# A change to a kernel

A Trainium2 kernel in raw Bass. Each change is traced through the code before it is run; then its result is given, and at the end why.

## The kernel

This version passes the check below. Parts that the changes do not touch are left out, as marked.

~~~python
from contextlib import ExitStack
import concourse.bass as bass
from concourse import mybir
F32 = mybir.dt.float32
F32R = mybir.dt.float32r
BF16 = mybir.dt.bfloat16
I32 = mybir.dt.int32
U8 = mybir.dt.uint8
ALU = mybir.AluOpType
ACT = mybir.ActivationFunctionType
AX = mybir.AxisListType
P = 128
H0, HD0 = 16, 16
H1, HD1 = 8, 32
GH = 4
G0, G1 = H0 // GH, H1 // GH
NG = G0 + G1
HM, PD, NS = 8, 64, 128
DI = HM * PD
TAPS = 4
MASKED = -(2.0 ** 100)
PADDED = -(2.0 ** 120)
EPS = 1e-5
ATANH = [1.0 / n for n in (17, 15, 13, 11, 9, 7, 5, 3)]
def xattn_mamba(nc, x, xt, ctxt, mask, maskt, mask1, wq0, bq0, wk0, bk0, wv0, bv0, wo0, bo0, ln_g, ln_b,
                norm_w, w_in, conv_w, conv_b, dt_bias, a_log, d_skip, gnorm_w, w_out, ca_w, ca_b,
                wq1, wk1, wv1, wo1, out):
    B, T, D = x.shape
    S = ctxt.shape[2]
    QT = T // P
    DT = D // P
    KT = -(-S // P)
    SP = KT * P
    LAST = S - (KT - 1) * P
    SE = S + S % 2
    CHUNKS = [(c, min(512, SE - c)) for c in range(0, SE, 512)]
    KCH = [(c, min(512, S - c)) for c in range(0, S, 512)]
    NC = len(CHUNKS)
    VW = HD0 + 1
    VROW = H0 * VW + 32 - VW
    RAW = GH * QT * NC + 1
    NPJ0 = DT + NC + KT + NC
    NPJ = 2 * NPJ0
    NPIECE = QT * NC + KT + 1
    NCH = 2 * DI // P // 2 + 2
    XT = DI // P
    DCONST = 22
    LEAD = 1
    NLOAD = 26
    SPN = 7 + len(ATANH) + 2
    CORDER = [XT, XT + 1] + list(range(XT))
    with ExitStack() as ctx:
        def sb(name, shape, dt):
            return ctx.enter_context(nc.sbuf_tensor(name, shape, dt))
        def sem(name):
            return ctx.enter_context(nc.semaphore(name))
# ... lines 57 to 83 left out
        after = sb("after", [P, P], F32)
# ... lines 85 to 88 left out
        KS = [sb(f"KS{i}", [P, GH, SP], F32R) for i in range(2)]
        QS = [sb(f"QS{i}", [P, GH, T], F32R) for i in range(2)]
# ... lines 91 to 106 left out
        def at(name, shape, dt):
            n = 1
            for s in shape[1:]:
                n *= s
            off = place[0]
            place[0] += -(-n * (2 if dt is BF16 else 4) // 32) * 32
            return nc.alloc_sbuf_tensor_at(name, shape, dt, offset=off)
        PR = at("PR", [P, 2, GH, T], F32)
# ... lines 115 to 117 left out
        ctxn = at("ctxn", [P, G0, T], F32)
        rs = at("rs", [P, T], F32)
        top_attention = place[0]
        xt_s = ctxn[:, 0:DT, :]
        place[0] = base
        xc = at("xc", [P, NCH, T], F32)
        zs = at("zs", [P, XT, T], F32)
# ... lines 125 to 136 left out
        GM = at("GM", [P, P], F32)
# ... lines 138 to 148 left out
        zsrc = nc.dram_tensor("const_rows", (34, GH * T), F32, kind="Internal").ap()
        ps = ctx.enter_context(nc.psum_tensor("ps", [P, 8, 512], F32))
# ... lines 151 to 155 left out
        s_ctx = sem("s_ctx")
        s_xt = sem("s_xt")
        s_x = sem("s_x")
        s_stage = [sem(f"s_stage{i}") for i in range(2)]
        s_conv = sem("s_conv")
# ... lines 161 to 163 left out
        s_projfree = sem("s_projfree")
        s_kst = [sem(f"s_kst{i}") for i in range(2)]
        s_qst = [sem(f"s_qst{i}") for i in range(2)]
        s_mload = [sem(f"s_mload{i}") for i in range(2)]
# ... lines 168 to 173 left out
        s_s = sem("s_s")
        s_p = sem("s_p")
        s_pv = sem("s_pv")
        s_ctxn = sem("s_ctxn")
        s_sum = sem("s_sum")
        s_rs = sem("s_rs")
        s_norm = sem("s_norm")
        s_o = sem("s_o")
        s_xb = sem("s_xb")
        s_y = sem("s_y")
# ... lines 184 to 222 left out
        s_yp = sem("s_yp")
# ... lines 224 to 244 left out
        f = lambda a: a.bitcast(F32)
        def alone(eng):
            eng.nop(nofuse=True)
        PJ = []
        for layer in range(2):
            q = [(layer, "q", i) for i in range(DT)]
            k = [[(layer, "k", (i, c)) for c in range(NC)] for i in range(DT)]
            v = [(layer, "v", i) for i in range(KT)]
            PJ += q + k[0] + v + k[1] if layer == 0 else k[0] + v + k[1] + q
        pj_index = {item: n for n, item in enumerate(PJ)}
        hi_index = {}
        for item in PJ:
            if item[1] != "v":
                hi_index[item] = len(hi_index)
        NHI = len(hi_index)
        FRONT = PJ[:DT + NC + KT]
        MID = PJ[DT + NC + KT:NPJ0]
        SECOND = PJ[NPJ0:NPJ - DT]
        LASTQ = PJ[NPJ - DT:]
        pj_bank = {}
        for n, item in enumerate(FRONT):
            pj_bank[item] = n % 4
        for item in MID:
            pj_bank[item] = 7
        for n, item in enumerate(SECOND):
            pj_bank[item] = 6 + n % 2
        for n, item in enumerate(LASTQ):
# ... lines 272 to 274 left out
        for item in PJ:
            pj_before[item] = last_in.get((item in FRONT, pj_bank[item]))
            last_in[(item in FRONT, pj_bank[item])] = item
        KCUM = [G0 * 16, 2 * G0 * 16, 2 * G0 * 16 + 48]
        QCUM = [80, 160, 224]
        KPER, QPER, MPER = KCUM[-1], QCUM[-1], 96
        PIECES = [(0, i, c, n) for i in range(QT) for c, n in KCH]
        PIECES += [(1, i, 0, T) for i in range(KT - 1)] + [(1, KT - 1, 0, T // 2), (1, KT - 1, T // 2, T // 2)]
        assert len(PIECES) == NPIECE and NPIECE % 2 == 0
        HALF = NPIECE // 2
        def piece_dram(b, piece):
            kind, i, c, n = piece
            if kind == 0:
                return mask[b, i * P:(i + 1) * P, c:c + n], P, n
            rows = P if i < KT - 1 else LAST
            return maskt[b, i * P:i * P + rows, c:c + n], rows, n
        def raw_after(step):
            n = RAW - 1
            lo, hi = 1, KT - 2
            if step < lo or step > hi:
                return range(0)
            w = hi - lo + 1
            return range(n * (step - lo) // w, n * (step - lo + 1) // w)
        VEARLY = 4
        block = ctx.enter_context(nc.Block())
        @block.sync
        def _(sp):
# ... lines 302 to 346 left out
            def load_pieces(b, bnext, lo, hi, first):
                for n in range(lo, hi):
                    src, rows, w = piece_dram(bnext, PIECES[n])
                    if not first or n >= 2:
                        sp.wait_ge(s_conv, n - 1 if first else (b + 1) * NPIECE + n - 1)
                        alone(sp)
                    sp.dma_start(stage[0:rows, n % 2, 0:w], src).then_inc(s_stage[n % 2], 16)
            def load_ctx(bnext):
                sp.dma_start(ctxs[:, :, :], ctxt[bnext].rearrange("(k p) n -> p k n", p=P)).then_inc(s_ctx, 16)
            def load_xt(bnext):
                sp.dma_start(xt_s, xt[bnext].rearrange("(k p) n -> p k n", p=P)).then_inc(s_xt, 16)
            def stack_k(gi):
                slot, dst = gi % 2, KS[gi % 2]
                if gi < G0:
                    p0 = 64 * (gi % 2)
                    for n, part in enumerate((0, 1, 0, 1)):
                        sp.dma_start(f(dst[16 * n:16 * n + 16, :, 0:S]),
                                     f(khl[p0:p0 + 64, part, 0:S])).then_inc(s_kst[slot], 16)
                else:
                    for n, part in enumerate((0, 1, 0)):
                        sp.dma_start(f(dst[32 * n:32 * n + 32, :, 0:S]),
                                     f(khl[:, part, 0:S])).then_inc(s_kst[slot], 16)
            def stack_q(gi):
                slot, dst = gi % 2, QS[gi % 2]
                if gi < G0:
                    p0 = 64 * (gi % 2)
                    for n, part in enumerate((0, 0, 1, 1)):
                        sp.dma_start(f(dst[16 * n:16 * n + 16, :, :]),
                                     f(qhl[p0:p0 + 64, gi // 2, part, :])).then_inc(s_qst[slot], 16)
                    sp.dma_start(f(dst[64:97, :, :]), zsrc[0:33, :].rearrange("p (h t) -> p h t", h=GH))\
                        .then_inc(s_qst[slot], 16)
                else:
                    for n, part in enumerate((0, 0, 1)):
                        sp.dma_start(f(dst[32 * n:32 * n + 32, :, :]),
                                     f(qhl[:, gi - G0, part, :])).then_inc(s_qst[slot], 16)
                    sp.dma_start(f(dst[96:97, :, :]), zsrc[33:34, :].rearrange("p (h t) -> p h t", h=GH))\
                        .then_inc(s_qst[slot], 16)
            def maxima_row(b, gi):
                sp.wait_ge(s_mrow, b * NG + gi + 1)
                alone(sp)
                for part in range(2):
                    sp.dma_start(f(QS[gi % 2][97 + part:98 + part, :, :]),
                                 f(mrow[gi % 2][16 * part:16 * part + 16, :])).then_inc(s_mload[gi % 2], 16)
            for first in (*s_kst, *s_qst, *s_mload, s_out):
                sp.nop(nofuse=True).then_inc(first, LEAD)
            load_ctx(0)
            load_xt(0)
            load_pieces(None, 0, 0, NPIECE, True)
            with sp.Fori(0, B) as b:
                bn = (b + 1) % B
                sp.wait_ge(s_out, LEAD + b * 16 * QT)
                alone(sp)
                sp.dma_start(xres[:, :, :], x[b].rearrange("(i p) d -> p i d", p=P)).then_inc(s_x, 16)
                sp.wait_ge(s_pv, LEAD + b * NG * KT)
                alone(sp)
                sp.wait_ge(s_projfree, b * NPJ + pj_index[(0, "k", (0, NC - 1))] + 1)
                alone(sp)
                for gi in range(2):
                    stack_k(gi)
                    stack_q(gi)
                maxima_row(b, 0)
                maxima_row(b, 1)
                for gi in range(2, G0):
                    sp.wait_ge(s_pv, LEAD + b * NG * KT + (gi - 1) * KT)
                    alone(sp)
                    sp.wait_ge(s_projfree, b * NPJ + pj_index[(0, "k", (1, NC - 1))] + 1)
                    alone(sp)
                    stack_k(gi)
                    stack_q(gi)
                    maxima_row(b, gi)
                for g in range(G1):
                    gi = G0 + g
                    sp.wait_ge(s_pv, LEAD + b * NG * KT + (gi - 1) * KT)
                    alone(sp)
                    sp.wait_ge(s_projfree, b * NPJ + pj_index[(1, "k", (g, NC - 1))] + 1)
                    alone(sp)
                    stack_k(gi)
                load_ctx(bn)
                sp.wait_ge(s_projfree, b * NPJ + NPJ)
                alone(sp)
                for g in range(G1):
                    stack_q(G0 + g)
                maxima_row(b, G0)
                load_pieces(b, bn, 0, HALF, False)
                maxima_row(b, G0 + 1)
                load_pieces(b, bn, HALF, NPIECE, False)
                for i in range(QT):
                    sp.wait_ge(s_fin, LEAD + b * QT + i + 1)
                    alone(sp)
                    sp.dma_start(out[b, i * P:(i + 1) * P, :], xres[:, i, :]).then_inc(s_out, 16)
                load_xt(bn)
            sp.wait_ge(s_out, LEAD + B * QT * 16)
            sp.wait_ge(s_ctx, (B + 1) * 16)
            sp.wait_ge(s_xt, (B + 1) * 16)
        @block.gpsimd
        def _(pool):
            nc.gpsimd.memset(wo0_s[:, :, :], 0.0).then_inc(s_const, 1)
            nc.gpsimd.memset(ident[:, :], 0.0).then_inc(s_const, 1)
# ... lines 445 to 455 left out
            nc.gpsimd.affine_select(out=pv, in_=pv, compare_op=ALU.not_equal, fill=1.0, base=-HD0,
                                    pattern=[[-32, GH], [0, 32]], channel_multiplier=1).then_inc(s_const, 1)
            def convert(n, count):
                kind, i, c, w = PIECES[n]
                rows = P if kind == 0 or i < KT - 1 else LAST
                dst = maskq[:, i, c:c + w] if kind == 0 else maskk[0:rows, i, c:c + w]
                pool.wait_ge(s_stage[n % 2], count)
                alone(pool)
                nc.gpsimd.tensor_scalar(dst, stage[0:rows, n % 2, 0:w], 0.0, MASKED, ALU.is_equal, ALU.mult)\
                    .then_inc(s_conv, 1)
            def pad_masks():
                nc.gpsimd.memset(maskq[:, :, S:SE], PADDED)
                nc.gpsimd.memset(maskk[:, KT - 1, :], PADDED).then_inc(s_vfix, 1)
# ... lines 469 to 473 left out
            with pool.Fori(0, B) as b:
                pool.wait_ge(s_pv, LEAD + b * NG * KT)
                alone(pool)
                nc.gpsimd.memset(v0[:, :, 0:H0 * VW].rearrange("p k (h c) -> p k h c", c=VW)[:, :, :, HD0:VW], 1.0)
# ... lines 478 to 551 left out
        def _(pe):
# ... lines 553 to 556 left out
            def project(b, item):
                layer, kind, i = item
                n, bank = pj_index[item], pj_bank[item]
                if pj_before[item] is not None:
                    pe.wait_ge(s_projfree, b * NPJ + pj_index[pj_before[item]] + 1)
                for k in range(DT):
                    if kind == "q":
                        o = ps[:, bank, 0:T]
                        l = (wq0_s, wq1_s)[layer][:, k, i * P:(i + 1) * P]
                        r = (xt_s, xn)[layer][:, k, :]
                    elif kind == "k":
                        c, w = KCH[i[1]]
                        o = ps[:, bank, 0:w]
                        l = (wk0_s, wk1_s)[layer][:, k, i[0] * P:(i[0] + 1) * P]
                        r = ctxs[:, k, c:c + w]
                    else:
                        rows = P if i < KT - 1 else LAST
                        o = ps[0:rows, bank, 0:D]
                        l = ctxs[:, k, i * P:i * P + rows]
                        r = (wv0_s, wv1_s)[layer][:, k, :]
                    mm = pe.matmul(o, l, r, start=(k == 0), stop=(k == DT - 1))
                mm.then_inc(s_proj, 1)
            def raw_scores(b, gi, k):
                idx = gi * RAW + k
                if k == 0:
                    pe.wait_ge(s_kst[gi % 2], LEAD + b * KPER + KCUM[gi // 2])
                    pe.wait_ge(s_qst[gi % 2], LEAD + b * QPER + QCUM[gi // 2])
                pe.wait_ge(s_rawfree, LEAD + b * NG * RAW + max(idx - 1, 0))
                h, i, c = k // (QT * NC), k // NC % QT, k % NC
                c0, w = CHUNKS[c]
                rows = 97 if gi >= G0 else 96
                pe.matmul(ps[:, 4 + idx % 2, 0:w], QS[gi % 2][0:rows, h, i * P:(i + 1) * P],
                          KS[gi % 2][0:rows, h, c0:c0 + w], start=True, stop=True).then_inc(s_raw, 1)
            def turn_maxima(b, gi):
                idx = gi * RAW + RAW - 1
                pe.wait_ge(s_rawfree, LEAD + b * NG * RAW + idx - 1)
                pe.wait_ge(s_nm, b * NG + gi + 1)
                pe.transpose(ps[0:32, 4 + idx % 2, 0:P], f(nm[:, :]), ident[:, :]).then_inc(s_raw, 1)
            def scores(b, gi, t):
                for half in range(2):
                    n = (gi * KT + t) * 2 + half
                    if n >= 2:
                        pe.wait_ge(s_p, b * 2 * NG * KT + n - 1)
                    for e in range(2):
                        h = 2 * half + e
                        o = ps[:, 2 * half + e, :]
                        mm = pe.matmul(o, KS[gi % 2][0:99, h, t * P:(t + 1) * P], QS[gi % 2][0:99, h, :],
                                       start=True, stop=(gi >= G0))
                        if gi < G0:
                            mm = pe.matmul(o, identb[:, :], maskk[:, t, :], start=False, stop=True)
                    mm.then_inc(s_s, 1)
            def times_v(b, gi, t):
                if t == 0:
                    if gi == G0:
                        pe.wait_ge(s_projfree, b * NPJ + NPJ)
                    else:
                        pe.wait_ge(s_ctxn, LEAD + b * NG + gi)
                    if gi > G0:
                        pe.wait_ge(s_rs, b * NG + gi)
                pe.wait_ge(s_p, b * 2 * NG * KT + (gi * KT + t + 1) * 2)
                for j in range(GH):
                    if gi < G0:
                        h = gi * GH + j
                        l = v0[:, t, h * VW:h * VW + 32]
                    else:
                        h = (gi - G0) * GH + j
                        l = v1[:, t, h * HD1:(h + 1) * HD1]
                    mm = pe.matmul(ps[32 * j:32 * j + 32, 6, :], l, PR[:, t % 2, j, :],
                                   start=(t == 0), stop=(t == KT - 1), tile_position=(0, 32 * j))
                if gi >= G0:
                    for j in range(GH):
                        mm = pe.matmul(ps[32 * j:32 * j + 32, 7, :], ones[:, 0:32], PR[:, t % 2, j, :],
                                       start=(t == 0), stop=(t == KT - 1), tile_position=(0, 32 * j))
                mm.then_inc(s_pv, 1)
            def spread_sums(b, g):
                pe.wait_ge(s_ctxn, LEAD + b * NG + g + 1)
                pe.wait_ge(s_projfree, b * NPJ + NPJ0)
                if g > 0:
                    pe.wait_ge(s_rs, b * NG + g)
                pe.matmul(ps[:, 7, :], pick[:, :], ctxn[:, g, :], start=True, stop=True).then_inc(s_sum, 1)
            def group(b, gi, follow):
                for t in range(KT + 1):
                    if t == 0:
                        pe.wait_ge(s_mload[gi % 2], LEAD + b * MPER + 32 * (gi // 2 + 1))
                    if t < KT:
                        scores(b, gi, t)
                    if t == 2 and 0 < gi < G0:
                        spread_sums(b, gi - 1)
                    if follow:
                        for k in raw_after(t):
                            raw_scores(b, gi + 1, k)
                        if t == KT - 1:
                            turn_maxima(b, gi + 1)
                    if t >= 1:
                        times_v(b, gi, t - 1)
            for first in (s_pv, s_yp):
                pe.nop(nofuse=True).then_inc(first, LEAD)
            with pe.Fori(0, B) as b:
                pe.wait_ge(s_xt, 16 * (b + 1))
                pe.wait_ge(s_ctx, 16 * (b + 1))
                pe.wait_ge(s_fin, LEAD + b * QT)
                for item in FRONT[:DT + NC + VEARLY]:
                    project(b, item)
                rest = FRONT[DT + NC + VEARLY:]
                for k in range(RAW - 1):
                    raw_scores(b, 0, k)
                    if k % 4 == 3 and rest:
                        project(b, rest.pop(0))
                turn_maxima(b, 0)
                pe.wait_ge(s_conv, (b + 1) * NPIECE)
                pe.wait_ge(s_projfree, b * NPJ + len(FRONT))
                pe.wait_ge(s_vfix, 2 + 2 * b)
                for g in range(G0):
                    group(b, g, g + 1 < G0)
                    if g == 0:
                        for item in MID:
                            project(b, item)
                spread_sums(b, G0 - 1)
                pe.wait_ge(s_norm, LEAD + b * NG + G0)
                for i in range(QT):
                    for g in range(G0):
# ... lines 678 to 682 left out
                def fill(n, items):
                    for _ in range(min(n, len(items))):
                        project(b, items.pop(0))
                pe.wait_ge(s_rs, b * NG + G0)
                fill(8, second)
                pe.wait_ge(s_y, QT * (b + 1))
# ... lines 689 to 718 left out
                for c in range(QT):
# ... lines 720 to 760 left out
                    for h in range(HM):
# ... lines 762 to 765 left out
                        if c > 0:
                            mm = pe.matmul(o, Hst[:, h * PD:(h + 1) * PD], Ce[:, h, :], start=False, stop=True,
                                           tile_position=(0, 64 * e))
                    mm.then_inc(s_yp, 1)
                    if c < QT - 1:
                        pe.wait_ge(s_dx2, b * (QT - 1) + c + 1)
                        pe.wait_ge(s_btok, b * (QT - 1) + c + 1)
                        if c > 0:
                            pe.wait_ge(s_h, LEAD + b * (QT - 1) + c)
                        pe.matmul(ps[:, 3, :], btok[:, :], dx2[:, :], start=True, stop=True).then_inc(s_hp, 1)
                fill(len(second), second)
                fill(len(late), late)
# ... lines 778 to 794 left out
                pe.wait_ge(s_xn1, DT * (b + 1))
                for item in LASTQ:
                    project(b, item)
                for k in range(RAW - 1):
                    raw_scores(b, G0, k)
                turn_maxima(b, G0)
                for g in range(G1):
                    group(b, G0 + g, g + 1 < G1)
                pe.wait_ge(s_norm, LEAD + b * NG + NG)
                for i in range(QT):
                    for g in range(G1):
# ... lines 806 to 809 left out
        def _(act):
            act.wait_ge(s_w, 16 * (NLOAD + GH))
            nc.scalar.activation(a_c, a_c, ACT.Exp).then_inc(s_aconst, 1)
            act.wait_ge(s_dconst, DCONST)
            def high_part(b, item):
                layer, kind, i = item
                bank = pj_bank[item]
                if kind == "q":
                    for slot in range(2):
                        act.wait_ge(s_qst[slot], LEAD + b * QPER + (QCUM[1] if layer else 0))
                    dst, src = qhl[:, i, 0, :], ps[:, bank, 0:T]
                    bias, scale = (bq_c[:, i:i + 1], 1.0) if layer == 0 else (0.0, keep1_c)
                else:
                    if layer == 0:
                        for slot in range(2):
                            act.wait_ge(s_kst[slot], LEAD + b * KPER + (KCUM[0] if i[0] else 0))
                    elif i[0] == 0:
                        for slot in range(2):
                            act.wait_ge(s_kst[slot], LEAD + b * KPER + KCUM[1])
                    else:
                        act.wait_ge(s_kst[0], LEAD + b * KPER + KCUM[2])
                    c, w = KCH[i[1]]
                    dst, src = khl[:, 0, c:c + w], ps[:, bank, 0:w]
                    bias, scale = (bk_c[:, i[0]:i[0] + 1], 1.0) if layer == 0 else (0.0, 1.0)
                act.wait_ge(s_proj, b * NPJ + pj_index[item] + 1)
                nc.scalar.activation(dst, src, ACT.Identity, bias=bias, scale=scale).then_inc(s_hi, 1)
            def exponentials(b, gi):
                scale = (HD0 if gi < G0 else HD1) ** -0.5
                for t in range(KT):
                    act.wait_ge(s_pv, LEAD + b * NG * KT + max(gi * KT + t - 1, 0))
                    for half in range(2):
                        act.wait_ge(s_s, b * 2 * NG * KT + (gi * KT + t) * 2 + half + 1)
                        nc.scalar.activation(PR[:, t % 2, 2 * half:2 * half + 2, :], ps[:, 2 * half:2 * half + 2, :],
                                             ACT.Exp, scale=scale).then_inc(s_p, 1)
                act.wait_ge(s_pv, LEAD + b * NG * KT + (gi + 1) * KT)
                if gi == G0:
                    pass
                g = gi if gi < G0 else gi - G0
                nc.scalar.activation(ctxn[:, g, :], ps[:, 6, :], ACT.Copy).then_inc(s_ctxn, 1)
            act.nop(nofuse=True).then_inc(s_ctxn, LEAD)
            with act.Fori(0, B) as b:
                for item in FRONT:
                    if item[1] != "v":
                        high_part(b, item)
                for gi in range(G0):
                    exponentials(b, gi)
                    if gi == 0:
                        for item in MID:
                            high_part(b, item)
                for item in SECOND[:NC]:
                    high_part(b, item)
                act.wait_ge(s_xst, b + 1)
                for k in range(DT):
                    nc.scalar.activation(xn[:, k, :], ps[:, k, :], ACT.Copy, scale=nw_c[:, k:k + 1]).then_inc(s_xn, 1)
                def copy_raw(n):
                    bank = (3 + n) % 4
                    act.wait_ge(s_in, b * (1 + NCH + XT) + 2 + n)
                    if n < 2:
                        act.wait_ge(s_pad, b + 1)
                    else:
                        act.wait_ge(s_conv4, b * NCH + n - 1)
                    nc.scalar.activation(rawc[:, n % 2, TAPS - 1:TAPS - 1 + T], ps[:, bank, :], ACT.Copy)\
                        .then_inc(s_rawcp, 1)
# ... lines 873 to 894 left out
                def square(c):
                    act.wait_ge(s_g, b * QT + c + 1)
                    cs = slice(c * P, (c + 1) * P)
                    nc.scalar.activation(zs[:, :, cs], yt[:, :, cs], ACT.Square).then_inc(s_g2, 1)
                for c in range(QT):
                    nb = b * QT + c
                    act.wait_ge(s_D, nb + 1)
                    act.wait_ge(s_yp, LEAD + nb)
                    nc.scalar.activation(Ld[:, :, :].rearrange("p h t -> p (h t)"),
                                         ps[:, 4:6, :].rearrange("p a n -> p (a n)"), ACT.Exp).then_inc(s_Ld, 1)
                    if c < QT - 1:
                        act.wait_ge(s_bt, b * (QT - 1) + c + 1)
                        if c > 0:
                            act.wait_ge(s_hp, b * (QT - 1) + c)
                        nc.scalar.activation(btok[:, :], ps[:, 3, 0:P], ACT.Copy).then_inc(s_btok, 1)
                    if c > 0:
                        act.wait_ge(s_cum, b * (QT - 1) + c)
# ... lines 912 to 921 left out
                                         scale=caw_c[:, k:k + 1]).then_inc(s_xn1, 1)
                for item in LASTQ:
                    high_part(b, item)
                for g in range(G1):
                    exponentials(b, G0 + g)
        @block.vector
        def _(dve):
            nconst = [0]
            def const(ins):
                ins.then_inc(s_dconst, 1)
                nconst[0] += 1
# ... lines 933 to 936 left out
            const(nc.vector.memset(vbuf[:, :], 0.0))
            dve.wait_ge(s_w, 16 * (NLOAD + GH))
            dve.wait_ge(s_const, 9)
            const(nc.vector.tensor_copy(identb[:, :], ident[:, :]))
# ... lines 941 to 955 left out
            dve.wait_ge(s_dconst, DCONST)
            def take(b, item):
                layer, kind, i = item
                n, bank = pj_index[item], pj_bank[item]
                if kind == "v":
                    dve.wait_ge(s_proj, b * NPJ + n + 1)
                    rows = P if i < KT - 1 else LAST
                    if layer == 0:
                        nc.vector.tensor_tensor(
                            v0[0:rows, i, 0:H0 * VW].rearrange("p (h c) -> p h c", c=VW)[:, :, 0:HD0],
                            ps[0:rows, bank, 0:D].rearrange("p (h c) -> p h c", c=HD0),
                            bv_s[0:rows, :].rearrange("p (h c) -> p h c", c=HD0), ALU.add).then_inc(s_projfree, 1)
                    else:
                        nc.vector.tensor_copy(v1[0:rows, i, :], ps[0:rows, bank, 0:D]).then_inc(s_projfree, 1)
                    return
                dve.wait_ge(s_hi, b * NHI + hi_index[item] + 1)
                if kind == "q":
                    hi, lo, src = qhl[:, i, 0, :], qhl[:, i, 1, :], ps[:, bank, 0:T]
                    scalar, op = (bq_c[:, i:i + 1], ALU.add) if layer == 0 else (keep1_c, ALU.mult)
                else:
                    c, w = KCH[i[1]]
                    hi, lo, src = khl[:, 0, c:c + w], khl[:, 1, c:c + w], ps[:, bank, 0:w]
                    scalar, op = (bk_c[:, i[0]:i[0] + 1], ALU.add) if layer == 0 else (1.0, ALU.mult)
                nc.vector.scalar_tensor_tensor(out=lo, in0=src, scalar=scalar, in1=f(hi), op0=op,
                                               op1=ALU.subtract).then_inc(s_projfree, 1)
            def raw_max(b, gi, k):
                idx = gi * RAW + k
                h, i, c = k // (QT * NC), k // NC % QT, k % NC
                c0, w = CHUNKS[c]
                dve.wait_ge(s_raw, b * NG * RAW + idx + 1)
                src, dst = ps[:, 4 + idx % 2, 0:w], mx[:, c, h * QT + i:h * QT + i + 1]
                if gi < G0:
                    alone(dve)
                    nc.vector.tensor_tensor_reduce(src, src, maskq[:, i, c0:c0 + w], 1.0, -3.0e38,
                                                   ALU.add, ALU.max, dst).then_inc(s_rawfree, 1)
                else:
                    nc.vector.tensor_reduce(dst, src, AX.X, ALU.max).then_inc(s_rawfree, 1)
            def maxima(b, gi):
                n = b * NG + gi + 1
                dve.wait_ge(s_rawfree, LEAD + b * NG * RAW + gi * RAW + RAW - 1)
                nc.vector.tensor_reduce(mxr[:, :], mx[:, :, :].rearrange("p c n -> p n c"), AX.X, ALU.max)\
                    .then_inc(s_mx, 1)
                dve.wait_ge(s_mx, n)
                nc.vector.tensor_scalar(nm[:, 0:16], mxr[:, :], -1.0, None, ALU.mult).then_inc(s_mhi, 1)
                dve.wait_ge(s_mhi, n)
                nc.vector.scalar_tensor_tensor(out=nm[:, 16:32], in0=mxr[:, :], scalar=-1.0, in1=f(nm[:, 0:16]),
                                               op0=ALU.mult, op1=ALU.subtract).then_inc(s_nm, 1)
            def maxima_rows(b, gi):
                idx = gi * RAW + RAW - 1
                dve.wait_ge(s_raw, b * NG * RAW + idx + 1)
                if gi >= 2:
                    dve.wait_ge(s_mload[gi % 2], LEAD + b * MPER + 32 * (gi // 2))
                else:
                    dve.wait_ge(s_mload[gi % 2], LEAD + b * MPER)
                nc.vector.tensor_copy(mrow[gi % 2][:, :], ps[0:32, 4 + idx % 2, 0:P]).then_inc(s_mrow, 1)
                dve.wait_ge(s_mrow, b * NG + gi + 1)
                nc.vector.memset(small[:, 1:2], 0.0).then_inc(s_rawfree, 1)
            def divide(b, gi):
                n = b * NG + gi + 1
                if gi < G0:
                    dve.wait_ge(s_sum, b * G0 + gi + 1)
                else:
                    dve.wait_ge(s_pv, LEAD + b * NG * KT + (gi + 1) * KT)
                    dve.wait_ge(s_ctxn, LEAD + n)
                dve.wait_ge(s_norm, LEAD + n - 1)
                nc.vector.reciprocal(rs[:, :], ps[:, 7, :]).then_inc(s_rs, 1)
                dve.wait_ge(s_rs, n)
                g = gi if gi < G0 else gi - G0
                nc.vector.tensor_tensor(ctxn[:, g, :], ctxn[:, g, :], rs[:, :], ALU.mult).then_inc(s_norm, 1)
            def group(b, gi, follow):
                for t in range(KT + 1):
                    if t == 0 and gi > G0:
                        divide(b, gi - 1)
                    if t == 2 and 0 < gi < G0:
                        divide(b, gi - 1)
                    if follow:
                        for k in raw_after(t):
                            raw_max(b, gi + 1, k)
                        if t == KT - 1:
                            maxima(b, gi + 1)
                            maxima_rows(b, gi + 1)
            for first in (s_rawfree, s_norm, s_h, s_fin):
                dve.nop(nofuse=True).then_inc(first, LEAD)
            with dve.Fori(0, B) as b:
                for item in FRONT[:DT + NC + VEARLY]:
                    take(b, item)
                dve.wait_ge(s_conv, (b + 1) * NPIECE)
                rest = FRONT[DT + NC + VEARLY:]
                for k in range(RAW - 1):
                    raw_max(b, 0, k)
                    if k % 4 == 3 and rest:
                        take(b, rest.pop(0))
                maxima(b, 0)
                maxima_rows(b, 0)
                for g in range(G0):
                    group(b, g, g + 1 < G0)
                    if g == 0:
                        for item in MID:
                            take(b, item)
                divide(b, G0 - 1)
                second = list(SECOND[:NC + KT])
                late = list(SECOND[NC + KT:])
                def fill(n, items):
                    for _ in range(min(n, len(items))):
                        take(b, items.pop(0))
# ... lines 1061 to 1092 left out
                def step(ins):
                    done[0] += 1
                    ins.then_inc(s_sp, 1)
                    dve.wait_ge(s_sp, b * SPN + done[0])
# ... lines 1097 to 1135 left out
                def gate_conv(n):
                    dve.wait_ge(s_th, b * NCH + n + 1)
                    nc.vector.scalar_tensor_tensor(out=xc[:, CORDER[n], :], in0=th[:, n % 2, :], scalar=1.0,
                                                   in1=xc[:, CORDER[n], :], op0=ALU.add, op1=ALU.mult)\
                        .then_inc(s_xc, 1)
# ... lines 1141 to 1203 left out
                                            ALU.subtract, ALU.mult).then_inc(s_xs1, 1)
                for item in LASTQ:
                    take(b, item)
                for k in range(RAW - 1):
                    raw_max(b, G0, k)
                maxima(b, G0)
                maxima_rows(b, G0)
                for g in range(G1):
                    group(b, G0 + g, g + 1 < G1)
                divide(b, NG - 1)
                for i in range(QT):
                    dve.wait_ge(s_o, b * 2 * QT + QT + i + 1)
                    nc.vector.tensor_tensor(xres[:, i, :], ps[:, i, 0:D], xres[:, i, :], ALU.add).then_inc(s_fin, 1)
def _by_channel(a, head_width, np):
    n = a.shape[-1]
    a = a.reshape(a.shape[:-1] + (n // (GH * head_width), GH, head_width))
    return np.ascontiguousarray(np.swapaxes(a, -1, -2).reshape(a.shape[:-3] + (n,)))
def kernel(**inputs):
# ... lines 1222 to 1246 left out
    args = [nc.dram_tensor(f"in_{k}", a.shape, mybir.dt.from_np(a.dtype), kind="ExternalInput").ap()
            for k, a in laid.items()]
    out = nc.dram_tensor("out_0", x.shape, mybir.dt.from_np(x.dtype), kind="ExternalOutput").ap()
# ... lines 1250 to 1252 left out
~~~

## The check

Each version is built for the chip and then run in the instruction-level simulator with its race detector on. The run must end, and the outputs must be finite and agree with the reference within bounds. A version can fail by a data race, a semaphore race, a deadlock, NaN or inf, wrong values, a read of memory that it has not written, or a refusal by the build. The simulator fills memory that was never written with NaN and refuses most reads of bytes that still belong to an earlier tile.

## Change 1, to the kernel above

~~~diff
--- before.py
+++ after.py
@@ -33,8 +33,10 @@
     SP = KT * P
     LAST = S - (KT - 1) * P
     SE = S + S % 2
-    CHUNKS = [(c, min(512, SE - c)) for c in range(0, SE, 512)]
-    KCH = [(c, min(512, S - c)) for c in range(0, S, 512)]
+    NCHUNK = -(-SE // 512)
+    CW = -(-SE // (2 * NCHUNK)) * 2
+    CHUNKS = [(c, min(CW, SE - c)) for c in range(0, SE, CW)]
+    KCH = [(c, min(CW, S - c)) for c in range(0, S, CW)]
     NC = len(CHUNKS)
     VW = HD0 + 1
     VROW = H0 * VW + 32 - VW
@@ -118,7 +120,7 @@
         ctxn = at("ctxn", [P, G0, T], F32)
         rs = at("rs", [P, T], F32)
         top_attention = place[0]
-        xt_s = ctxn[:, 0:DT, :]
+        xt_s = ctxn[:, G1:G1 + DT, :]
         place[0] = base
         xc = at("xc", [P, NCH, T], F32)
         zs = at("zs", [P, XT, T], F32)
@@ -177,6 +179,7 @@
         s_ctxn = sem("s_ctxn")
         s_sum = sem("s_sum")
         s_rs = sem("s_rs")
+        s_scopy = sem("s_scopy")
         s_norm = sem("s_norm")
         s_o = sem("s_o")
         s_xb = sem("s_xb")
@@ -250,22 +253,28 @@
             q = [(layer, "q", i) for i in range(DT)]
             k = [[(layer, "k", (i, c)) for c in range(NC)] for i in range(DT)]
             v = [(layer, "v", i) for i in range(KT)]
-            PJ += q + k[0] + v + k[1] if layer == 0 else k[0] + v + k[1] + q
+            if layer == 0:
+                steps = [[item] for item in v]
+                for c, item in enumerate(k[1]):
+                    steps[KT - 1 - 2 * (NC - c)].append(item)
+                FRONT = q + k[0]
+                PJ += FRONT + [item for s in steps for item in s]
+            else:
+                PJ += k[0] + v + k[1] + q
         pj_index = {item: n for n, item in enumerate(PJ)}
         hi_index = {}
         for item in PJ:
             if item[1] != "v":
                 hi_index[item] = len(hi_index)
         NHI = len(hi_index)
-        FRONT = PJ[:DT + NC + KT]
-        MID = PJ[DT + NC + KT:NPJ0]
         SECOND = PJ[NPJ0:NPJ - DT]
         LASTQ = PJ[NPJ - DT:]
         pj_bank = {}
         for n, item in enumerate(FRONT):
             pj_bank[item] = n % 4
-        for item in MID:
-            pj_bank[item] = 7
+        for s in steps:
+            for item in s:
+                pj_bank[item] = 7
         for n, item in enumerate(SECOND):
             pj_bank[item] = 6 + n % 2
         for n, item in enumerate(LASTQ):
@@ -282,20 +291,22 @@
         PIECES += [(1, i, 0, T) for i in range(KT - 1)] + [(1, KT - 1, 0, T // 2), (1, KT - 1, T // 2, T // 2)]
         assert len(PIECES) == NPIECE and NPIECE % 2 == 0
         HALF = NPIECE // 2
+        PIECE1, PIECE2 = QT * NC + 4, NPIECE - 8
         def piece_dram(b, piece):
             kind, i, c, n = piece
             if kind == 0:
                 return mask[b, i * P:(i + 1) * P, c:c + n], P, n
             rows = P if i < KT - 1 else LAST
             return maskt[b, i * P:i * P + rows, c:c + n], rows, n
-        def raw_after(step):
+        SLOTS = 6
+        def raw_after(step, slot):
             n = RAW - 1
-            lo, hi = 1, KT - 2
+            lo, hi = 1, KT - 3
             if step < lo or step > hi:
                 return range(0)
-            w = hi - lo + 1
-            return range(n * (step - lo) // w, n * (step - lo + 1) // w)
-        VEARLY = 4
+            w, at_slot = (hi - lo + 1) * SLOTS, (step - lo) * SLOTS + slot
+            return range(n * at_slot // w, n * (at_slot + 1) // w)
+        FEVERY = (RAW - 1) // (len(FRONT) + 1)
         block = ctx.enter_context(nc.Block())
         @block.sync
         def _(sp):
@@ -392,6 +403,10 @@
             load_ctx(0)
             load_xt(0)
             load_pieces(None, 0, 0, NPIECE, True)
+            sp.wait_ge(s_projfree, len(FRONT))
+            stack_k(0)
+            stack_q(0)
+            maxima_row(0, 0)
             with sp.Fori(0, B) as b:
                 bn = (b + 1) % B
                 sp.wait_ge(s_out, LEAD + b * 16 * QT)
@@ -399,12 +414,8 @@
                 sp.dma_start(xres[:, :, :], x[b].rearrange("(i p) d -> p i d", p=P)).then_inc(s_x, 16)
                 sp.wait_ge(s_pv, LEAD + b * NG * KT)
                 alone(sp)
-                sp.wait_ge(s_projfree, b * NPJ + pj_index[(0, "k", (0, NC - 1))] + 1)
-                alone(sp)
-                for gi in range(2):
-                    stack_k(gi)
-                    stack_q(gi)
-                maxima_row(b, 0)
+                stack_k(1)
+                stack_q(1)
                 maxima_row(b, 1)
                 for gi in range(2, G0):
                     sp.wait_ge(s_pv, LEAD + b * NG * KT + (gi - 1) * KT)
@@ -424,20 +435,29 @@
                 load_ctx(bn)
                 sp.wait_ge(s_projfree, b * NPJ + NPJ)
                 alone(sp)
+                load_xt(bn)
                 for g in range(G1):
                     stack_q(G0 + g)
+                load_pieces(b, bn, 0, PIECE1, False)
                 maxima_row(b, G0)
-                load_pieces(b, bn, 0, HALF, False)
+                load_pieces(b, bn, PIECE1, PIECE2, False)
                 maxima_row(b, G0 + 1)
-                load_pieces(b, bn, HALF, NPIECE, False)
+                sp.wait_ge(s_pv, LEAD + b * NG * KT + (G0 + 1) * KT)
+                alone(sp)
+                sp.wait_ge(s_projfree, (b + 1) * NPJ + len(FRONT))
+                alone(sp)
+                stack_k(0)
+                stack_q(0)
+                load_pieces(b, bn, PIECE2, NPIECE, False)
+                maxima_row(b + 1, 0)
                 for i in range(QT):
                     sp.wait_ge(s_fin, LEAD + b * QT + i + 1)
                     alone(sp)
                     sp.dma_start(out[b, i * P:(i + 1) * P, :], xres[:, i, :]).then_inc(s_out, 16)
-                load_xt(bn)
             sp.wait_ge(s_out, LEAD + B * QT * 16)
             sp.wait_ge(s_ctx, (B + 1) * 16)
             sp.wait_ge(s_xt, (B + 1) * 16)
+            sp.wait_ge(s_mload[0], LEAD + B * MPER + 32)
         @block.gpsimd
         def _(pool):
             nc.gpsimd.memset(wo0_s[:, :, :], 0.0).then_inc(s_const, 1)
@@ -592,7 +612,7 @@
                 pe.wait_ge(s_rawfree, LEAD + b * NG * RAW + idx - 1)
                 pe.wait_ge(s_nm, b * NG + gi + 1)
                 pe.transpose(ps[0:32, 4 + idx % 2, 0:P], f(nm[:, :]), ident[:, :]).then_inc(s_raw, 1)
-            def scores(b, gi, t):
+            def scores(b, gi, t, between):
                 for half in range(2):
                     n = (gi * KT + t) * 2 + half
                     if n >= 2:
@@ -604,15 +624,22 @@
                                        start=True, stop=(gi >= G0))
                         if gi < G0:
                             mm = pe.matmul(o, identb[:, :], maskk[:, t, :], start=False, stop=True)
-                    mm.then_inc(s_s, 1)
-            def times_v(b, gi, t):
+                        if e == 1:
+                            mm.then_inc(s_s, 1)
+                        if gi < G0:
+                            between(t, h)
+                        elif h % 2 == 1:
+                            between(t, h // 2)
+            def times_v(b, gi, t, between):
                 if t == 0:
                     if gi == G0:
                         pe.wait_ge(s_projfree, b * NPJ + NPJ)
                     else:
                         pe.wait_ge(s_ctxn, LEAD + b * NG + gi)
                     if gi > G0:
-                        pe.wait_ge(s_rs, b * NG + gi)
+                        pe.wait_ge(s_scopy, b * G1 + gi - G0)
+                if gi == 0:
+                    pe.wait_ge(s_projfree, b * NPJ + pj_index[steps[t][0]] + 1)
                 pe.wait_ge(s_p, b * 2 * NG * KT + (gi * KT + t + 1) * 2)
                 for j in range(GH):
                     if gi < G0:
@@ -624,10 +651,14 @@
                     mm = pe.matmul(ps[32 * j:32 * j + 32, 6, :], l, PR[:, t % 2, j, :],
                                    start=(t == 0), stop=(t == KT - 1), tile_position=(0, 32 * j))
                 if gi >= G0:
+                    between(t + 1, 2)
+                    between(t + 1, 3)
                     for j in range(GH):
                         mm = pe.matmul(ps[32 * j:32 * j + 32, 7, :], ones[:, 0:32], PR[:, t % 2, j, :],
                                        start=(t == 0), stop=(t == KT - 1), tile_position=(0, 32 * j))
                 mm.then_inc(s_pv, 1)
+                between(t + 1, 4)
+                between(t + 1, 5)
             def spread_sums(b, g):
                 pe.wait_ge(s_ctxn, LEAD + b * NG + g + 1)
                 pe.wait_ge(s_projfree, b * NPJ + NPJ0)
@@ -635,42 +666,47 @@
                     pe.wait_ge(s_rs, b * NG + g)
                 pe.matmul(ps[:, 7, :], pick[:, :], ctxn[:, g, :], start=True, stop=True).then_inc(s_sum, 1)
             def group(b, gi, follow):
+                def between(t, slot):
+                    if follow:
+                        for k in raw_after(t, slot):
+                            raw_scores(*follow, k)
                 for t in range(KT + 1):
+                    if t == 0 and 0 < gi < G0:
+                        spread_sums(b, gi - 1)
                     if t == 0:
                         pe.wait_ge(s_mload[gi % 2], LEAD + b * MPER + 32 * (gi // 2 + 1))
                     if t < KT:
-                        scores(b, gi, t)
-                    if t == 2 and 0 < gi < G0:
-                        spread_sums(b, gi - 1)
-                    if follow:
-                        for k in raw_after(t):
-                            raw_scores(b, gi + 1, k)
-                        if t == KT - 1:
-                            turn_maxima(b, gi + 1)
+                        scores(b, gi, t, between)
+                    if gi == 0 and t < KT:
+                        project(b, steps[t][0])
                     if t >= 1:
-                        times_v(b, gi, t - 1)
-            for first in (s_pv, s_yp):
-                pe.nop(nofuse=True).then_inc(first, LEAD)
+                        times_v(b, gi, t - 1, between)
+                    if gi == 0 and t < KT:
+                        for item in steps[t][1:]:
+                            project(b, item)
+                    if follow and t == KT - 2:
+                        turn_maxima(*follow)
+            def pass1_alone(b, gi, bf):
+                front = list(FRONT)
+                for k in range(RAW - 1):
+                    raw_scores(b, gi, k)
+                    if bf is not None and k % FEVERY == FEVERY - 1 and front:
+                        if len(front) == len(FRONT):
+                            pe.wait_ge(s_xt, 16 * (bf + 1))
+                            pe.wait_ge(s_ctx, 16 * (bf + 1))
+                        project(bf, front.pop(0))
+                turn_maxima(b, gi)
+            pe.wait_ge(s_xt, 16)
+            pe.wait_ge(s_ctx, 16)
+            for item in FRONT:
+                project(0, item)
+            pass1_alone(0, 0, None)
             with pe.Fori(0, B) as b:
-                pe.wait_ge(s_xt, 16 * (b + 1))
-                pe.wait_ge(s_ctx, 16 * (b + 1))
                 pe.wait_ge(s_fin, LEAD + b * QT)
-                for item in FRONT[:DT + NC + VEARLY]:
-                    project(b, item)
-                rest = FRONT[DT + NC + VEARLY:]
-                for k in range(RAW - 1):
-                    raw_scores(b, 0, k)
-                    if k % 4 == 3 and rest:
-                        project(b, rest.pop(0))
-                turn_maxima(b, 0)
                 pe.wait_ge(s_conv, (b + 1) * NPIECE)
-                pe.wait_ge(s_projfree, b * NPJ + len(FRONT))
                 pe.wait_ge(s_vfix, 2 + 2 * b)
                 for g in range(G0):
-                    group(b, g, g + 1 < G0)
-                    if g == 0:
-                        for item in MID:
-                            project(b, item)
+                    group(b, g, (b, g + 1) if g + 1 < G0 else None)
                 spread_sums(b, G0 - 1)
                 pe.wait_ge(s_norm, LEAD + b * NG + G0)
                 for i in range(QT):
@@ -795,11 +831,10 @@
                 pe.wait_ge(s_xn1, DT * (b + 1))
                 for item in LASTQ:
                     project(b, item)
-                for k in range(RAW - 1):
-                    raw_scores(b, G0, k)
-                turn_maxima(b, G0)
+                pass1_alone(b, G0, b + 1)
+                pe.wait_ge(s_projfree, (b + 1) * NPJ + len(FRONT))
                 for g in range(G1):
-                    group(b, G0 + g, g + 1 < G1)
+                    group(b, G0 + g, (b, G0 + g + 1) if g + 1 < G1 else (b + 1, 0))
                 pe.wait_ge(s_norm, LEAD + b * NG + NG)
                 for i in range(QT):
                     for g in range(G1):
@@ -841,21 +876,21 @@
                         act.wait_ge(s_s, b * 2 * NG * KT + (gi * KT + t) * 2 + half + 1)
                         nc.scalar.activation(PR[:, t % 2, 2 * half:2 * half + 2, :], ps[:, 2 * half:2 * half + 2, :],
                                              ACT.Exp, scale=scale).then_inc(s_p, 1)
+                    if gi == 0:
+                        for item in steps[t][1:]:
+                            high_part(b, item)
                 act.wait_ge(s_pv, LEAD + b * NG * KT + (gi + 1) * KT)
-                if gi == G0:
-                    pass
                 g = gi if gi < G0 else gi - G0
                 nc.scalar.activation(ctxn[:, g, :], ps[:, 6, :], ACT.Copy).then_inc(s_ctxn, 1)
+                if gi >= G0:
+                    act.wait_ge(s_norm, LEAD + b * NG + gi)
+                    nc.scalar.activation(rs[:, :], ps[:, 7, :], ACT.Copy).then_inc(s_scopy, 1)
             act.nop(nofuse=True).then_inc(s_ctxn, LEAD)
+            for item in FRONT:
+                high_part(0, item)
             with act.Fori(0, B) as b:
-                for item in FRONT:
-                    if item[1] != "v":
-                        high_part(b, item)
                 for gi in range(G0):
                     exponentials(b, gi)
-                    if gi == 0:
-                        for item in MID:
-                            high_part(b, item)
                 for item in SECOND[:NC]:
                     high_part(b, item)
                 act.wait_ge(s_xst, b + 1)
@@ -922,6 +957,8 @@
                                          scale=caw_c[:, k:k + 1]).then_inc(s_xn1, 1)
                 for item in LASTQ:
                     high_part(b, item)
+                for item in FRONT:
+                    high_part(b + 1, item)
                 for g in range(G1):
                     exponentials(b, G0 + g)
         @block.vector
@@ -1015,10 +1052,10 @@
                 if gi < G0:
                     dve.wait_ge(s_sum, b * G0 + gi + 1)
                 else:
-                    dve.wait_ge(s_pv, LEAD + b * NG * KT + (gi + 1) * KT)
+                    dve.wait_ge(s_scopy, b * G1 + gi - G0 + 1)
                     dve.wait_ge(s_ctxn, LEAD + n)
                 dve.wait_ge(s_norm, LEAD + n - 1)
-                nc.vector.reciprocal(rs[:, :], ps[:, 7, :]).then_inc(s_rs, 1)
+                nc.vector.reciprocal(rs[:, :], ps[:, 7, :] if gi < G0 else rs[:, :]).then_inc(s_rs, 1)
                 dve.wait_ge(s_rs, n)
                 g = gi if gi < G0 else gi - G0
                 nc.vector.tensor_tensor(ctxn[:, g, :], ctxn[:, g, :], rs[:, :], ALU.mult).then_inc(s_norm, 1)
@@ -1026,32 +1063,40 @@
                 for t in range(KT + 1):
                     if t == 0 and gi > G0:
                         divide(b, gi - 1)
-                    if t == 2 and 0 < gi < G0:
+                    if t == 0 and 0 < gi < G0:
                         divide(b, gi - 1)
-                    if follow:
-                        for k in raw_after(t):
-                            raw_max(b, gi + 1, k)
-                        if t == KT - 1:
-                            maxima(b, gi + 1)
-                            maxima_rows(b, gi + 1)
+                    if follow and follow[1] == 0 and t == 1:
+                        dve.wait_ge(s_conv, follow[0] * NPIECE + QT * NC)
+                    for slot in range(SLOTS):
+                        if gi == 0 and slot == GH and t < KT:
+                            take(b, steps[t][0])
+                        if follow:
+                            for k in raw_after(t, slot):
+                                raw_max(*follow, k)
+                    if gi == 0 and t < KT:
+                        for item in steps[t][1:]:
+                            take(b, item)
+                    if follow and t == KT - 3:
+                        maxima(*follow)
+                    if follow and t == KT - 2:
+                        maxima_rows(*follow)
             for first in (s_rawfree, s_norm, s_h, s_fin):
                 dve.nop(nofuse=True).then_inc(first, LEAD)
+            def pass1_alone(b, gi, bf):
+                front = list(FRONT)
+                for k in range(RAW - 1):
+                    raw_max(b, gi, k)
+                    if bf is not None and k % FEVERY == FEVERY - 1 and front:
+                        take(bf, front.pop(0))
+                maxima(b, gi)
+                maxima_rows(b, gi)
+            for item in FRONT:
+                take(0, item)
+            dve.wait_ge(s_conv, QT * NC)
+            pass1_alone(0, 0, None)
             with dve.Fori(0, B) as b:
-                for item in FRONT[:DT + NC + VEARLY]:
-                    take(b, item)
-                dve.wait_ge(s_conv, (b + 1) * NPIECE)
-                rest = FRONT[DT + NC + VEARLY:]
-                for k in range(RAW - 1):
-                    raw_max(b, 0, k)
-                    if k % 4 == 3 and rest:
-                        take(b, rest.pop(0))
-                maxima(b, 0)
-                maxima_rows(b, 0)
                 for g in range(G0):
-                    group(b, g, g + 1 < G0)
-                    if g == 0:
-                        for item in MID:
-                            take(b, item)
+                    group(b, g, (b, g + 1) if g + 1 < G0 else None)
                 divide(b, G0 - 1)
                 second = list(SECOND[:NC + KT])
                 late = list(SECOND[NC + KT:])
@@ -1204,12 +1249,9 @@
                                             ALU.subtract, ALU.mult).then_inc(s_xs1, 1)
                 for item in LASTQ:
                     take(b, item)
-                for k in range(RAW - 1):
-                    raw_max(b, G0, k)
-                maxima(b, G0)
-                maxima_rows(b, G0)
+                pass1_alone(b, G0, b + 1)
                 for g in range(G1):
-                    group(b, G0 + g, g + 1 < G1)
+                    group(b, G0 + g, (b, G0 + g + 1) if g + 1 < G1 else (b + 1, 0))
                 divide(b, NG - 1)
                 for i in range(QT):
                     dve.wait_ge(s_o, b * 2 * QT + QT + i + 1)
~~~

### Trace

1. The diff, hunk by hunk.
 - Chunks: `CW` replaces 512 in `CHUNKS` and `KCH`.
 - `xt_s` moves to `ctxn[:, G1:G1 + DT, :]`.
 - New semaphore `s_scopy`.
 - `FRONT` shrinks to q + k[0]. Layer-0 v and k[1] go to `steps`, bank 7.
 - `PIECE1`, `PIECE2`, `SLOTS`, a two-argument `raw_after` and `FEVERY`.
 - Sync: stack 0 and `maxima_row(0, 0)` before the loop. For the next batch these move to the loop's tail, and `load_xt` moves up.
 - PE: `between` hooks; `times_v` waits on `s_scopy` and on v projections; `spread_sums` earlier; two PE nops removed; FRONT and pass 1 hoisted; next-batch work in `pass1_alone(b, G0, b + 1)` and in the last group.
 - Act: step items, the copy of bank 7 to `rs`, hoisted high parts.
 - Vector: `divide` reads `rs` in layer 1, the order changes, and pass 1 is hoisted with a smaller `s_conv` wait.

2. Chunks. T is 512, since a full bank is copied into `ctxn[:, g, :]`. S is not printed, so take SE=1602 as an example: NCHUNK=4, CW=2*ceil(1602/8)=402, giving chunks 402, 402, 402, 396. With S=1601 `KCH` is 402, 402, 402, 395. All are at most 512, so each matmul fits one bank, and `stage` is wide enough. The count equals NC, and the RAW formula holds.

3. Piece ranges. In the same example KT=13 and NPIECE=16+13+1=30, so PIECE1=20 and PIECE2=22, in order. Would a smaller S invert them? NC=3 with KT=9 gives 16 and 14, which would duplicate pieces. S is not visible, so this stays conditional.

4. `xt_s` in `ctxn` groups 2 and 3. Layer 1 writes only `ctxn[:, 0:2]`. `load_xt(bn)` follows `s_projfree >= b * NPJ + NPJ`, so LASTQ has been taken and layer 0's output matmuls are long over. The FRONT reads for b+1 wait on `s_xt >= 16 * (bf + 1)`: 32 at b=0, matching the prologue load plus this one. Some overlaid mamba buffers are in omitted lines, but LASTQ depends on `s_xn1`, late in that phase.

5. Stack semaphores. KCUM=[64,128,176], KPER=176. Prologue `stack_k(0)` adds 64 to slot 0, so `raw_scores(0,0,0)` waits for LEAD+64, met. FRONT for b+1 waits for LEAD+(b+1)*176 in both slots; slot 0 has 64+64+48 and slot 1 the same, so khl is overwritten only after every stack read of it. `stack_k(0)` at the tail follows `s_pv` for group G0, so `KS[0]` would be free. These leads come from the sync nops, which are kept.

6. Prologue trip. PE waits for s_xt=16 and s_ctx=16, then projects FRONT (banks 0 to 3). Act's q high part needs `s_qst >= LEAD + 0`, supplied by sync. Its waits mention no `s_pv`. Vector takes after `s_hi`. Sync waits for `s_projfree >= len(FRONT)`, then stacks. `raw_scores` waits on `s_rawfree >= LEAD + ...`, led by the vector nop placed before `pass1_alone`. So pass 1 of group 0 runs to its end and `mrow` is loaded: `s_mload[0]` = LEAD+32.

7. Is the padded mask column ready at the vector's smaller wait `QT * NC`? The call to `pad_masks` is in omitted lines. It must precede the last maskk conversion, which overwrites part of its rows, but its position against the first maskq piece is not shown. The point stays open and would at most be a possible race.

8. The removed PE lines are
 `for first in (s_pv, s_yp):` / `pe.nop(nofuse=True).then_inc(first, LEAD)`.
 Are they put back anywhere? The added PE text runs `def pass1_alone`, `pe.wait_ge(s_xt, 16)`, `pe.wait_ge(s_ctx, 16)`, the FRONT loop, `pass1_alone(0, 0, None)`, then `with pe.Fori`. No nop is there. The remaining lead lists are sync's (`s_kst`, `s_qst`, `s_mload`, `s_out`), act's `s_ctxn`, and vector's (`s_rawfree`, `s_norm`, `s_h`, `s_fin`). Neither `s_pv` nor `s_yp` is in them. The omitted lines are unchanged by the diff, and the passing code gave s_pv its one LEAD here; a second lead elsewhere would have offset all its counts. LEAD=1, so s_pv starts the loop at 0, not 1.

9. First trip of the loop with s_pv=0.
 - Act, `exponentials(0, 0)`, t=0: `act.wait_ge(s_pv, LEAD + b * NG * KT + max(gi * KT + t - 1, 0))` asks for s_pv >= 1.
 - The only printed increment of s_pv is the end of `times_v`: `mm.then_inc(s_pv, 1)`.
 - `times_v(0, 0, 0)` waits for `s_p >= 2`, and s_p rises only in `exponentials`, behind the act wait.
 Each needs the other, whatever the schedule.

10. The same loss closes further cycles. Pool opens its loop with `pool.wait_ge(s_pv, LEAD + b * NG * KT)`, value 1, before the v0 ones memset. PE waits for `s_vfix >= 2` before its first group, and pool must pass that wait to finish batch 0's v0 setup (its increment is omitted). Sync waits for the same s_pv >= 1 before `stack_k(1)`. Even if one of these were passed by a hidden increment of s_vfix, step 9 still blocks.

11. Could something else release s_pv? Act's and vector's prologue contain no increment of it. Calls to `between` before the first `times_v` only run `raw_scores(0, 1, k)`, and those need `s_kst[1]` from sync's blocked `stack_k(1)`. No way out. `s_yp` has a like fault: act waits for `s_yp >= LEAD + nb`, value 1 at nb=0, before the exponent that precedes the chunk's y matmuls. It is met later and never reached.

12. Remaining places, briefly. In layer 1, bank 7 is copied by act to `rs` after `s_pv` and `s_norm`, and `times_v` waits on `s_scopy` (1 for gi=5, b=0) before bank 7 restarts. The reciprocal in place waits for `s_scopy`. The v waits in group 0 use `steps[t][0]`, projected one step before. Bank 7 turns are serialised by `pj_before`. All stand if the loop could start.

13. Weighing. The pad column and the piece ranges are only conditional. The lost LEAD of `s_pv` is certain on every schedule and stops group 0 of batch 0: act waits for s_pv=1 while PE can raise it only after act's exponentials. The forecast is that the run stops with all engines waiting, a deadlock.

Verdict before the run: it deadlocks (chance of passing: 2 in 100).

### Result

The version deadlocked.

~~~text
DeadlockException: Deadlock detected!
simulate(): machine quiescent with 6 timeline(s) still parked — deadlock:
  Core 0: PL waits for PE, PE waits for PL.
  The program has branches, so an instruction said to be still to come may never run.
  Core 0: PL is stuck at I-830 (EventSemaphore, just before kernel.py:497): s_pv (Sem129) is 0 and must be >= 1. PE I-1312 (Matmult, kernel.py:651) would add 1, but comes 39 instructions after I-9031, where PE is stuck; 77 more instructions would add to it.
  Core 0: PE is stuck at I-9031 (FusedRegOps, just before kernel.py:623): s_vfix (Sem111) is 1 and must be >= 2. PL I-832 (Memset, kernel.py:498) would add 1, but comes 2 instructions after I-830, where PL is stuck; 1 more instruction would add to it.
  Core 0: SP is stuck at I-253 (EventSemaphore, just before kernel.py:374): s_pv (Sem129) is 0 and must be >= 1. PE I-1312 (Matmult, kernel.py:651) would add 1, but comes 39 instructions after I-9031, where PE is stuck; 77 more instructions would add to it.
  Core 0: DVE is stuck at I-6392 (TensorTensor, kernel.py:1001): s_proj (Sem112) is 6 and must be >= 7. PE I-1248 (Matmult, kernel.py:597) would add 1, but comes 10 instructions after I-9031, where PE is stuck; 45 more instructions would add to it.
  Core 0: ACT is stuck at I-9046 (FusedRegOps, just before kernel.py:877): s_pv (Sem129) is 0 and must be >= 1. PE I-1312 (Matmult, kernel.py:651) would add 1, but comes 39 instructions after I-9031, where PE is stuck; 77 more instructions would add to it.
~~~

## Trying a fix

Steps 8 to 10 found it. `s_pv` (Sem129) is 0 where PL, SP and ACT need 1, and PE's own I-1312 lies 39 instructions beyond I-9031. PE waits there for `s_vfix` 2, held at 1 because PL is parked. DVE's `s_proj` shortage, 6 against 7, follows from PE's stop.

~~~diff
--- before.py
+++ after.py
@@ -697,4 +697,6 @@
                         project(bf, front.pop(0))
                 turn_maxima(b, gi)
+            for first in (s_pv, s_yp):
+                pe.nop(nofuse=True).then_inc(first, LEAD)
             pe.wait_ge(s_xt, 16)
             pe.wait_ge(s_ctx, 16)
~~~

The two nops wait for nothing, so `s_pv` and `s_yp` each reach 1 before PE's prologue, as every count assumes. PL can then raise `s_vfix` to 2, and ACT can start its exponentials. The message's 78 adds to `s_pv` give KT=13, so the piece ranges hold. What remains is likely the pad column behind the smaller `s_conv` wait, and left-out waits that the hoisted work may meet. Passing is more likely than not. Chance of passing: 77 in 100.

The patched version passed the check.

The run confirms that the two leads suffice: with them back, the program ends and the race detector reports nothing; the patched version was not run on a chip. The patch cures the fault: it supplies a missing count, adds no wait, and gives up neither an overlap nor a part of the change. `s_yp`, the other place with the same slip, is mended too, though no run tested either lead alone. The pad column's place stays in left-out lines.

## Why change 1 failed

A wait written as LEAD plus a count is met at the point meant for it only if something supplies LEAD, and the increment that does so must itself wait for nothing that those waits gate. A wait that starts earlier is only held until it arrives. Before the change the PE nops directly ahead of `with pe.Fori` supplied the lead of `s_pv` and of `s_yp`. A chip would hang too, since the Trainium skill's page on debugging hangs names unsatisfiable semaphore waits as a cause; not run.

The trace in hindsight. The forecast was right. Steps 8, 9 and 10 hold and decide the case. Step 9's ACT cycle is real, but PE stopped earlier, in the cycle of step 10.

The result settles step 3's doubt. With KT = 13, S lies between 1537 and 1664, so NC = 4, `PIECE1` = 20 and `PIECE2` = 22. Step 7 rested on left-out lines; the patched version passed the race detector, which says nothing of the chip. Step 10 rested on an omitted `s_vfix` increment, which the message supplies. That the `s_yp` lead of step 11 is missing follows from the printed lines; that the chunk's y matmuls wait for ACT's exponential, which would close a cycle there, rests on left-out lines, and no run reached it.

To carry over. When a prologue is rewritten to hoist work out of a loop, list every semaphore whose waits carry an offset such as LEAD and find the increment that supplies it; then check that this increment waits for nothing that those waits gate.
